# Moving the per-slot row copy and the final residual add of the expert phase from the scalar and vector engines to GpSimd

A Trainium2 kernel in raw Bass, reviewed for correctness before it was run.

## The reference

~~~python
import numpy as np
import jax
import jax.numpy as jnp
def _softmax(x, axis=-1):
    return jax.nn.softmax(x, axis=axis)
def _gelu(x):
    return jax.nn.gelu(x, approximate=True)
def _silu(x):
    return jax.nn.silu(x)
def _sigmoid(x):
    return jax.nn.sigmoid(x)
def _layernorm(x, axis=-1, eps=1e-05):
    m = jnp.mean(x, axis=axis, keepdims=True)
    v = jnp.var(x, axis=axis, keepdims=True)
    return (x - m) / jnp.sqrt(v + eps)
def _scatter_add(tgt, idx, src, axis=0):
    return tgt.at[idx].add(src)
def _segment_sum(src, seg, n):
    return jax.ops.segment_sum(src, seg, n)
kernel_name = 'mk_adaln_d1_jaxref_r8_eeecfd'
def setup_inputs(seed: int=0):
    np.random.seed(seed)
    _w = jnp.asarray
    def _L0_attn_setup():
        import jax, jax.numpy as jnp
        import numpy as np
        B, L, E, H = (2, 512, 128, 16)
        D = E // H
        CHUNK = 32
        def _linear_attention(x, W_qkv, W_out):
            Bz, Lz, Ez = x.shape
            scale = D ** (-0.5)
            qkv = x @ W_qkv.T
            qkv = qkv.reshape(Bz, Lz, 3, H, D).transpose(2, 0, 3, 1, 4)
            q, k, v = (qkv[0], qkv[1], qkv[2])
            q = (jax.nn.elu(q) + 1.0) * scale
            k = jax.nn.elu(k) + 1.0
            nc = Lz // CHUNK
            def to_chunks(t):
                return t.reshape(Bz, H, nc, CHUNK, D).transpose(2, 0, 1, 3, 4)
            qc, kc, vc = (to_chunks(q), to_chunks(k), to_chunks(v))
            causal = jnp.tril(jnp.ones((CHUNK, CHUNK), dtype=x.dtype))
            def step(carry, inp):
                S, Z = carry
                qi, ki, vi = inp
                attn = jnp.einsum('bhld,bhmd->bhlm', qi, ki) * causal
                num = jnp.einsum('bhlm,bhme->bhle', attn, vi) + jnp.einsum('bhld,bhde->bhle', qi, S)
                den = attn.sum(-1) + jnp.einsum('bhld,bhd->bhl', qi, Z)
                S = S + jnp.einsum('bhmd,bhme->bhde', ki, vi)
                Z = Z + ki.sum(axis=2)
                return ((S, Z), (num, den))
            S0 = jnp.zeros((Bz, H, D, D), dtype=x.dtype)
            Z0 = jnp.zeros((Bz, H, D), dtype=x.dtype)
            _, (num, den) = jax.lax.scan(step, (S0, Z0), (qc, kc, vc))
            num = num.transpose(1, 2, 0, 3, 4).reshape(Bz, H, Lz, D)
            den = den.transpose(1, 2, 0, 3).reshape(Bz, H, Lz)
            den = jnp.maximum(den, 1e-06)
            out = num / den[..., None]
            out = out.transpose(0, 2, 1, 3).reshape(Bz, Lz, Ez)
            return out @ W_out.T
        key = jax.random.key(seed)
        k1, k2, k3 = jax.random.split(key, 3)
        x = jax.random.normal(k1, (B, L, E), dtype=jnp.float32)
        W_qkv = jax.random.normal(k2, (3 * E, E), dtype=jnp.float32) * 0.02
        W_out = jax.random.normal(k3, (E, E), dtype=jnp.float32) * 0.02
        return {'x': x, 'W_qkv': W_qkv, 'W_out': W_out}
    _L0_attn_in = _L0_attn_setup()
    def _L0_ffn_setup():
        import jax, jax.numpy as jnp
        import numpy as np
        HIDDEN = 128
        NUM_EXPERTS = 8
        TOP_K = 2
        B, S = (2, 256)
        key = jax.random.key(seed)
        k1, k2, k3, k4, k5 = jax.random.split(key, 5)
        d, dff, E = (HIDDEN, 4 * HIDDEN, NUM_EXPERTS)
        x = jax.random.normal(k1, (B, S, d), dtype=jnp.float32)
        W1 = jax.random.normal(k2, (E, d, dff), dtype=jnp.float32) * (1.0 / np.sqrt(d))
        b1 = jax.random.normal(k3, (E, dff), dtype=jnp.float32) * 0.01
        W2 = jax.random.normal(k4, (E, dff, d), dtype=jnp.float32) * (1.0 / np.sqrt(dff))
        b2 = jax.random.normal(k5, (E, d), dtype=jnp.float32) * 0.01
        return {'x': x, 'W1': W1, 'b1': b1, 'W2': W2, 'b2': b2}
    _L0_ffn_in = _L0_ffn_setup()
    _L0_c = _w((lambda *s: np.random.randn(*s).astype(np.float32) * 0.05)(2, 128))
    _L0_wmod = _w((lambda *s: np.random.randn(*s).astype(np.float32) * 0.05)(128, 6 * 128) * 128 ** (-0.5))
    _d = {'L0_attn_x': _L0_attn_in['x'], 'L0_attn_W_qkv': _L0_attn_in['W_qkv'], 'L0_attn_W_out': _L0_attn_in['W_out'], 'L0_ffn_W1': _L0_ffn_in['W1'], 'L0_ffn_b1': _L0_ffn_in['b1'], 'L0_ffn_W2': _L0_ffn_in['W2'], 'L0_ffn_b2': _L0_ffn_in['b2'], 'L0_c': _L0_c, 'L0_wmod': _L0_wmod}
    _x0 = _d['L0_attn_x']
    _d['L0_attn_x'] = jax.random.normal(jax.random.fold_in(jax.random.key(seed), 1), (2, 1024, 128), dtype=_x0.dtype)
    del _x0
    return _d
def reference(L0_attn_x, L0_attn_W_qkv, L0_attn_W_out, L0_ffn_W1, L0_ffn_b1, L0_ffn_W2, L0_ffn_b2, L0_c, L0_wmod):
    def _L0_attn_ref(x, W_qkv, W_out):
        import jax, jax.numpy as jnp
        import numpy as np
        B, L, E, H = (2, 512, 128, 16)
        D = E // H
        CHUNK = 32
        def _linear_attention(x, W_qkv, W_out):
            Bz, Lz, Ez = x.shape
            scale = D ** (-0.5)
            qkv = x @ W_qkv.T
            qkv = qkv.reshape(Bz, Lz, 3, H, D).transpose(2, 0, 3, 1, 4)
            q, k, v = (qkv[0], qkv[1], qkv[2])
            q = (jax.nn.elu(q) + 1.0) * scale
            k = jax.nn.elu(k) + 1.0
            nc = Lz // CHUNK
            def to_chunks(t):
                return t.reshape(Bz, H, nc, CHUNK, D).transpose(2, 0, 1, 3, 4)
            qc, kc, vc = (to_chunks(q), to_chunks(k), to_chunks(v))
            causal = jnp.tril(jnp.ones((CHUNK, CHUNK), dtype=x.dtype))
            def step(carry, inp):
                S, Z = carry
                qi, ki, vi = inp
                attn = jnp.einsum('bhld,bhmd->bhlm', qi, ki) * causal
                num = jnp.einsum('bhlm,bhme->bhle', attn, vi) + jnp.einsum('bhld,bhde->bhle', qi, S)
                den = attn.sum(-1) + jnp.einsum('bhld,bhd->bhl', qi, Z)
                S = S + jnp.einsum('bhmd,bhme->bhde', ki, vi)
                Z = Z + ki.sum(axis=2)
                return ((S, Z), (num, den))
            S0 = jnp.zeros((Bz, H, D, D), dtype=x.dtype)
            Z0 = jnp.zeros((Bz, H, D), dtype=x.dtype)
            _, (num, den) = jax.lax.scan(step, (S0, Z0), (qc, kc, vc))
            num = num.transpose(1, 2, 0, 3, 4).reshape(Bz, H, Lz, D)
            den = den.transpose(1, 2, 0, 3).reshape(Bz, H, Lz)
            den = jnp.maximum(den, 1e-06)
            out = num / den[..., None]
            out = out.transpose(0, 2, 1, 3).reshape(Bz, Lz, Ez)
            return out @ W_out.T
        return _linear_attention(x, W_qkv, W_out)
    def _L0_ffn_ref(x, W1, b1, W2, b2):
        import jax, jax.numpy as jnp
        import numpy as np
        HIDDEN = 128
        NUM_EXPERTS = 8
        TOP_K = 2
        B, S = (2, 256)
        Bm, Sm, d = x.shape
        E = W1.shape[0]
        x_flat = x.reshape(-1, d)
        h = jnp.mod(x_flat[:, :TOP_K].sum(axis=1).astype(jnp.int32), E)
        sel = jnp.stack([h, jnp.mod(h + 1, E)], axis=1)
        def step(acc, params):
            e, W1e, b1e, W2e, b2e = params
            w = jnp.any(sel == e, axis=1).astype(x.dtype) / TOP_K
            y = jnp.maximum(x_flat @ W1e + b1e, 0.0) @ W2e + b2e
            return (acc + w[:, None] * y, None)
        init = jnp.zeros_like(x_flat)
        out_flat, _ = jax.lax.scan(step, init, (jnp.arange(E), W1, b1, W2, b2))
        return out_flat.reshape(Bm, Sm, d)
    x = L0_attn_x
    mod = (_silu(L0_c) @ L0_wmod).reshape(L0_c.shape[0], 6, 1, -1)
    sa, ca, ga, sb, cb, gb = (mod[:, 0], mod[:, 1], mod[:, 2], mod[:, 3], mod[:, 4], mod[:, 5])
    ga = (2 * (ga >= 0) - 1) * jnp.maximum(jnp.abs(ga), 0.25)
    gb = (2 * (gb >= 0) - 1) * jnp.maximum(jnp.abs(gb), 0.25)
    h = _layernorm(x, axis=-1) * (1 + ca) + sa
    x = x + ga * _L0_attn_ref(h, L0_attn_W_qkv, L0_attn_W_out)
    h = _layernorm(x, axis=-1) * (1 + cb) + sb
    x = x + gb * _L0_ffn_ref(h, L0_ffn_W1, L0_ffn_b1, L0_ffn_W2, L0_ffn_b2)
    return x
_drawn_inputs = setup_inputs
def setup_inputs(seed=0):
    import zlib
    import numpy as np
    out = dict(_drawn_inputs(seed))
    spreads = {}
    factors = {'L0_attn_W_qkv': 8.0, 'L0_attn_W_out': 8.0, 'L0_ffn_b1': 45.216, 'L0_ffn_b2': 32.261}
    for name, (base, spread) in spreads.items():
        noise = np.random.default_rng([zlib.crc32(name.encode()), seed]).standard_normal(out[name].shape)
        drawn = base * np.exp(spread * noise) if base else spread * noise
        out[name] = jnp.asarray(drawn.astype(out[name].dtype))
    for name, factor in factors.items():
        out[name] = (out[name] * factor).astype(out[name].dtype)
    return out
~~~

## The kernel before

This version passed the check below.

Parts that the change does not touch are left out, as marked.

~~~python
from contextlib import ExitStack
import concourse.bass as bass
from concourse import mybir
F32 = mybir.dt.float32
F16 = mybir.dt.float16
I32 = mybir.dt.int32
ALU = mybir.AluOpType
ACT = mybir.ActivationFunctionType
AX = mybir.AxisListType
P = 128
B, L, E = 2, 1024, 128
HEADS = 16
D = E // HEADS
CHUNK = 32
HALF = 4
HALVES = L // (P * HALF)
STEPS = B * HALVES
TILES = B * L // P
CPT = P // CHUNK
CPH = HALF * CPT
HG = P // CHUNK
GROUPS = HEADS // HG
GW = HG * D + HG
NUM = HG * D
OW = GROUPS * GW
EXPERTS = 8
FF = 512
FC = FF // P
SLOTS = TILES + EXPERTS - 1
PLACES = TILES
NO_PLACE = EXPERTS * PLACES
LN_EPS = 1e-5
SCALE = float(D) ** -0.5
RSQRT_SEED = float(0x5F3759DF)
W = HALF * P
SPREAD = 32.0
def build(nc, x_d, wqkv_d, wout_d, w1_d, b1_d, w2_d, b2_d, c_d, wmod_d, out_d):
    rows_d = nc.dram_tensor("rows_x1_h2", (B * L, 2 * E), F32, kind="Internal").ap()
    with ExitStack() as ctx:
        def sb(name, shape, dtype=F32):
            return ctx.enter_context(nc.sbuf_tensor(name, [P, *shape], dtype))
        def sem(name):
            return ctx.enter_context(nc.semaphore(name))
        ps = ctx.enter_context(nc.psum_tensor("ps", [P, 8, 512], F32))
# ... lines 45 to 71 left out
        part_i = sb("part_i", [1], I32)
        part_f = sb("part_f", [1])
        part_far = sb("part_far", [1])
        part_i2 = sb("part_i2", [3], I32)
# ... lines 76 to 80 left out
        den_mask = sb("den_mask", [HG])
        def two(name, shape, dtype=F32):
            return [sb(f"{name}{h}", shape, dtype) for h in range(2)]
        def one(name, shape, dtype=F32):
# ... lines 85 to 93 left out
        rs_b = sb("rs_b", [TILES])
        xn = two("xn", [HALF, E])
        part_a = sb("part_a", [5 * W + CPH * HG * CHUNK])
        h_t, e_q, e_k, k_t, e_kt_rows = [[part_a[:, k * W:(k + 1) * W]] * 2 for k in range(5)]
# ... lines 98 to 102 left out
        q_t = [arena[:, h * W:(h + 1) * W] for h in range(2)]
        q_hi = two("q_hi", [W], F16)
        q_lo = two("q_lo", [W], F16)
        k_hi = one("k_hi", [W], F16)
        k_lo = one("k_lo", [W], F16)
        kx_all = sb("kx_all", [2, 2, CPH, HG, CHUNK], F16)
        kx_hi = [kx_all[:, 0, h, :, :, :] for h in range(2)]
        kx_lo = [kx_all[:, 1, h, :, :, :] for h in range(2)]
        k_tok = two("k_tok", [HALF, P])
        v_tok = two("v_tok", [HALF, GROUPS, GW])
        vx = [arena[:, 2 * W + h * CPH * OW:2 * W + (h + 1) * CPH * OW]
              .rearrange("p (c g n) -> p c g n", c=CPH, g=GROUPS) for h in range(2)]
# ... lines 115 to 117 left out
        b2 = part[0][:, :, :, :].rearrange("p t c o -> p (t c o)")[:, 0:(EXPERTS + 1) * E] \
            .rearrange("p (e d) -> p e d", d=E)
        state = two("state", [HALF + 1, OW])
        den = two("den", [HEADS])
        rden = two("rden", [HEADS])
        heads_out = one("heads_out", [HALF, E])
        a_t = one("a_t", [W])
# ... lines 125 to 128 left out
        gate_sgn = a_t[0][:, :].rearrange("p (b k e) -> p b k e", b=B, k=2)
        rt_s = two("rt_s", [2 * HALF])
        rt_t = two("rt_t", [2 * HALF])
        rt_i = two("rt_i", [2 * HALF], I32)
        rt_f = two("rt_f", [2 * HALF])
        rt_m = two("rt_m", [2 * HALF])
        rt_g = sb("rt_g", [TILES])
        rt_r = two("rt_r", [2 * HALF])
        rt_k = two("rt_k", [2 * HALF])
        rt_i2 = sb("rt_i2", [2 * HALF], I32)
        rt_i3 = sb("rt_i3", [2 * HALF], I32)
        onehot = sb("onehot", [TILES, EXPERTS], F16)
        earlier = sb("earlier", [STEPS - 1, EXPERTS], F16)
        rank_sb = sb("rank_sb", [HALF, EXPERTS])
        rank8 = two("rank8", [2 * HALF, EXPERTS])
        oh_place = two("oh_place", [2 * HALF, P], F16)
        oh_token = two("oh_token", [2 * HALF, P], F16)
        table = sb("table", [P])
        table16 = sb("table16", [P], F16)
        total = sb("total", [EXPERTS])
        tot_i = sb("tot_i", [EXPERTS], I32)
        tiles_of = sb("tiles_of", [EXPERTS])
        ends = two("ends", [EXPERTS])
        passed = sb("passed", [SLOTS, EXPERTS])
        weighed = sb("weighed", [SLOTS, EXPERTS])
        slot_g = sb("slot_g", [SLOTS])
        slot_b = sb("slot_b", [SLOTS])
        slot_c = sb("slot_c", [SLOTS])
        slot_gi = sb("slot_gi", [SLOTS], I32)
        slot_gm = sb("slot_gm", [SLOTS], I32)
        pick = sb("pick", [SLOTS], F16)
        tok_f = sb("tok_f", [SLOTS])
        tok_e = sb("tok_e", [SLOTS])
        src_f = sb("src_f", [SLOTS])
        src_i = sb("src_i", [SLOTS], I32)
        dst_f = sb("dst_f", [SLOTS])
        dst_i = sb("dst_i", [SLOTS], I32)
        second = sb("second", [SLOTS])
        first = sb("first", [SLOTS])
        got = arena[:, :].rearrange("p (n a e) -> p n a e", n=SLOTS, a=2)
        h_row = two("h_row", [E])
        h_hi = two("h_hi", [P], F16)
        h_lo = two("h_lo", [P], F16)
        w1_now = [flat[:, k * 2 * FF:(k + 1) * 2 * FF].bitcast(F16).rearrange("p (x a f) -> p x a f", x=2, a=2)
                  for k in range(2)]
        hid = [part[0][:, :, :, :].rearrange("p t c o -> p (t c o)")[:, k * 2 * FF:(k + 1) * 2 * FF]
               .rearrange("p (x c t) -> p x c t", x=2, c=FC) for k in range(2)]
        b2_now = kx_all[:, :, :, :, :, :].rearrange("p a h c k m -> p (a h c k m)").bitcast(F32)[:, 0:SLOTS * E] \
            .rearrange("p (n e) -> p n e", n=SLOTS)
        b1_now = sb("b1_now", [SLOTS, 2 * FC])
        y_b = sb("y_b", [E])
        gate_a = two("gate_a", [E])
        gate_b = sb("gate_b", [E])
        y_g = sb("y_g", [E])
        done = got[:, :, 0, :]
        in_small = sem("in_small")
        in_x0 = sem("in_x0")
        in_x = sem("in_x")
        in_w1 = sem("in_w1")
        in_w2 = sem("in_w2")
        in_b2 = sem("in_b2")
        const = sem("const")
        masks = sem("masks")
        setup_pe = sem("setup_pe")
        setup_act = sem("setup_act")
        setup_dve = sem("setup_dve")
        dve_cols = sem("dve_cols")
        dve_gates = sem("dve_gates")
        dve_stats = sem("dve_stats")
        b2_ready = sem("b2_ready")
        dve_xn = sem("dve_xn")
        pool_xn = sem("pool_xn")
        pe_xT = sem("pe_xT")
        pe_q = sem("pe_q")
        pe_k = sem("pe_k")
        pe_vT = sem("pe_vT")
        pe_kv = sem("pe_kv")
        pe_vx = sem("pe_vx")
        pe_qk = sem("pe_qk")
        pe_ds = sem("pe_ds")
        pe_o = sem("pe_o")
        pe_aT = sem("pe_aT")
        pe_y = sem("pe_y")
        pe_rank = sem("pe_rank")
        pe_perm = sem("pe_perm")
        act_h = sem("act_h")
        act_eq = sem("act_eq")
        act_ek = sem("act_ek")
        act_vTx = sem("act_vTx")
        act_vt = sem("act_vt")
        act_qhi = sem("act_qhi")
        act_khi = sem("act_khi")
        act_kx = sem("act_kx")
        act_vx = sem("act_vx")
        act_aT = sem("act_aT")
        act_rank = sem("act_rank")
        dve_q = sem("dve_q")
        dve_k = sem("dve_k")
        dve_kt = sem("dve_kt")
        dve_qlo = sem("dve_qlo")
        dve_klo = sem("dve_klo")
        dve_kx = sem("dve_kx")
        dve_at = sem("dve_at")
        dve_sm = sem("dve_sm")
        dve_st = sem("dve_st")
        dve_ao = sem("dve_ao")
        dve_x1 = sem("dve_x1")
        dve_h2 = sem("dve_h2")
        dve_perm = sem("dve_perm")
        pool_oh = sem("pool_oh")
        pool_v = sem("pool_v")
        dve_oh = sem("dve_oh")
        dve_v = sem("dve_v")
        dve_run = sem("dve_run")
        pe_total = sem("pe_total")
        dve_pick = sem("dve_pick")
        pe_slots = sem("pe_slots")
        dve_slots = sem("dve_slots")
        rows_out = sem("rows_out")
        gathered_even = sem("gathered_even")
        gathered_odd = sem("gathered_odd")
        gathered = (gathered_even, gathered_odd)
        act_row = sem("act_row")
        pe_hT = sem("pe_hT")
        act_hT = sem("act_hT")
        pool_w1 = sem("pool_w1")
        act_w1hi = sem("act_w1hi")
        pool_w1lo = sem("pool_w1lo")
        act_bias = sem("act_bias")
        dve_w1 = sem("dve_w1")
        dve_hlo = sem("dve_hlo")
        pe_w1 = sem("pe_w1")
        act_hid = sem("act_hid")
        act_hid2 = sem("act_hid2")
        dve_hid = sem("dve_hid")
        act_gate = sem("act_gate")
        pe_y2 = sem("pe_y2")
        y_free = sem("y_free")
        dve_done = sem("dve_done")
        scattered = sem("scattered")
        turns = sem("turns")
        def wait_alone(eng, semaphore, value):
            eng.wait_ge(semaphore, value)
            eng.sem_inc(turns, 1)
        TURNS = range(-1, STEPS + 1)
        def parts_of(u):
            return u + 1 < STEPS, 0 <= u < STEPS, u > 0
        def banks_of(s):
            return (3, 2, 0, 1, 5) if s == 0 else (3, 2, 3, 2, 3)
        block = ctx.enter_context(nc.Block())
        @block.sync
        def _(sp):
            with nc.allow_non_contiguous_dma(reason="rows of experts"):
                sp.dma_start(x_all[:, 0:HALF, :], x_d[0:W, :].rearrange("(t p) e -> p t e", p=P)).then_inc(in_x0, 16)
                sp.dma_start(c_rows[0:B, :], c_d).then_inc(in_small, 16)
                sp.dma_start(wqkv[:, :, :], wqkv_d.rearrange("(g o) e -> o g e", o=P)).then_inc(in_small, 16)
                sp.dma_start(wmod[:, :], wmod_d).then_inc(in_small, 16)
                sp.dma_start(wout[:, :], wout_d).then_inc(in_small, 16)
                sp.dma_start(b1_rows[0:EXPERTS * FC, :], b1_d.rearrange("e (c p) -> (e c) p", p=P)).then_inc(in_small, 16)
                sp.dma_start(x_all[:, HALF:, :], x_d[W:, :].rearrange("(t p) e -> p t e", p=P)).then_inc(in_x, 16)
                sp.dma_start(b2[:, 0:EXPERTS, :], b2_d.rearrange("e d -> (e d)").partition_broadcast(P)
                             .rearrange("p (e d) -> p e d", d=E)).then_inc(in_b2, 16)
                sp.dma_start(b2[:, EXPERTS, :], b2_d[0, :].partition_broadcast(P)).then_inc(in_b2, 16)
                w1_v = w1_d.rearrange("e d f -> d e f")
                w2_v = w2_d.rearrange("e (c p) d -> p e c d", p=P)
                for e in range(EXPERTS):
                    sp.dma_start(w1[:, e, :], w1_v[:, e, :]).then_inc(in_w1, 16)
                    sp.dma_start(w2[:, e, :, :], w2_v[:, e, :, :]).then_inc(in_w2, 16)
                sp.dma_start(w1[:, EXPERTS, :], w1_v[:, 0, :]).then_inc(in_w1, 16)
                sp.dma_start(w2[:, EXPERTS, :, :], w2_v[:, 0, :, :]).then_inc(in_w2, 16)
                for s in range(STEPS):
                    sp.wait_ge(dve_h2, s + 1)
                    if s:
                        sp.wait_ge(rows_out, 16 * s)
                    sp.dma_start(rows_d[s * W:(s + 1) * W, :].rearrange("(t p) c -> p t c", p=P),
                                 rows[s % 2][:, :, :, :].rearrange("p t a e -> p t (a e)")).then_inc(rows_out, 16)
                sp.wait_ge(rows_out, 16 * STEPS)
        @block.gpsimd
        def _(pool):
# ... lines 308 to 314 left out
            g.iota(part_i[:, :], pattern=[[1, 1]], base=0, channel_multiplier=1)
            g.iota(part_f[:, :], pattern=[[1, 1]], base=0, channel_multiplier=1, **imprecise)
            g.iota(token1[:, :], pattern=[[P, TILES]], base=1, channel_multiplier=1, **imprecise)
            g.iota(col_head[:, :, 0:NUM].rearrange("p g (h d) -> p g h d", d=D),
# ... lines 319 to 399 left out
                    g.tensor_scalar(oh_place[0][:, j, :], iota_row[:, :], t[:, j:j + 1], None, ALU.is_equal)
                    last = g.tensor_scalar(oh_token[0][:, j, :], iota_row[:, :], k[:, j:j + 1],
                                           token1[:, tile:tile + 1], ALU.is_equal, ALU.mult)
                return last
            def norm_x(s):
                if s >= 2:
                    pool.wait_ge(pe_xT, s - 1)
                for j in range(HALF):
                    t = s * HALF + j
                    last = g.tensor_scalar(xn[s % 2][:, j, :], x_all[:, t, :], mean_var[:, t, 0:1], rstd[:, t:t + 1],
                                           ALU.subtract, ALU.mult)
                last.then_inc(pool_xn, 1)
            pool.wait_ge(in_x, 16)
            pool.wait_ge(dve_stats, 1)
            norm_x(1)
            norm_x(2)
            pool.wait_ge(in_w1, 16 * (EXPERTS + 1))
            g.tensor_scalar(w1[:, :, :], w1[:, :, :], SPREAD, None, ALU.mult).then_inc(pool_w1, 1)
            for c in range(STEPS - 2):
                pool.wait_ge(dve_h2, c + 1)
                expert_of(c).then_inc(pool_oh, 1)
                if c == 0:
                    norm_x(3)
            for c in range(STEPS - 2):
                pool.wait_ge(act_rank, c + 1)
                if c:
                    pool.wait_ge(pe_perm, c)
                place_of(c).then_inc(pool_v, 1)
            pool.wait_ge(act_w1hi, 1)
            g.tensor_tensor(w1_parts[:, :, 1, :], w1[:, :, :], w1_parts[:, :, 0, :], ALU.subtract).then_inc(pool_w1lo, 1)
            pool.wait_ge(rows_out, 16 * STEPS)
            pool.wait_ge(dve_slots, 1)
            def gather(n):
                if n >= 2:
                    pool.wait_ge(gathered[n % 2], 16 * (n // 2))
                g.indirect_dma_start(out=got[:, n, :, :].rearrange("p a e -> p (a e)"), out_offset=None,
                                     in_=rows_d, in_offset=bass.IndirectOffsetOnAxis(ap=src_i[:, n:n + 1], axis=0)
                                     ).then_inc(gathered[n % 2], 16)
            ahead = 4
            for n in range(ahead):
                gather(n)
            for n in range(SLOTS):
                if n + ahead < SLOTS:
                    gather(n + ahead)
                pool.wait_ge(dve_done, n + 1)
                g.indirect_dma_start(out=out_d, out_offset=bass.IndirectOffsetOnAxis(ap=dst_i[:, n:n + 1], axis=0),
                                     in_=done[:, n, :], in_offset=None, bounds_check=B * L - 1, oob_is_err=False
                                     ).then_inc(scattered, 16)
            pool.wait_ge(scattered, 16 * SLOTS)
        @block.scalar
        def _(act):
            a = nc.scalar
            act.wait_ge(setup_pe, 1)
            a.activation(silu_tmp[:, :], ps[:, 0, 0:B], ACT.Exp, scale=-1.0)
            a.activation(c_t[:, :], ps[:, 0, 0:B], ACT.Copy).then_inc(setup_act, 1)
            a.activation(w_t[:, :], ps[:, 1, 0:3 * E], ACT.Copy)
            a.activation(wo_t[:, :], ps[:, 2, 0:E], ACT.Copy)
            a.activation(b1[:, 0:EXPERTS * FC], ps[:, 3, 0:EXPERTS * FC], ACT.Copy, scale=SPREAD ** 2)
            a.activation(b1[:, EXPERTS * FC:], ps[:, 3, 0:FC], ACT.Copy, scale=SPREAD ** 2).then_inc(setup_act, 1)
            act.wait_ge(dve_cols, 1)
            def spread_values(s, f):
                act.wait_ge(pe_vx, s * CPT + f + 1)
                a.activation(vx[s % 2][:, 4 * f:4 * f + 4, :, 0:NUM].rearrange("p c g n -> p (c g) n"),
                             ps[:, 2 + f % 2, :].rearrange("p (c n) -> p c n", n=NUM), ACT.Copy).then_inc(act_vx, 1)
            def high_parts(s):
                act.wait_ge(dve_q, s + 1)
                a.activation(q_hi[s % 2][:, :], q_t[s % 2][:, :], ACT.Copy, scale=SPREAD).then_inc(act_qhi, 1)
                act.wait_ge(dve_k, s + 1)
                a.activation(k_hi[s % 2][:, :], k_t[s % 2][:, :], ACT.Copy, scale=SPREAD).then_inc(act_khi, 1)
            for u in TURNS:
                has_a, has_b, has_c = parts_of(u)
                s, h, b = u + 1, (u + 1) % 2, (u + 1) // HALVES
                c = u - 1
                if has_c and has_b:
                    act.wait_ge(pe_aT, c + 1)
                    if c == 0:
                        act.wait_ge(dve_gates, 1)
                    a.activation(a_t[0][:, :], ps[:, 6, :], ACT.Copy).then_inc(act_aT, 1)
                elif has_c:
                    for n in range(2):
                        act.wait_ge(pe_aT, c + 1 + n)
                        a.activation(a_t[0][:, n * 2 * P:(n + 1) * 2 * P], ps[:, 2 - 2 * n, 0:2 * P],
                                     ACT.Copy).then_inc(act_aT, 1)
                if has_a:
                    act.wait_ge(pe_xT, s + 1)
# ... lines 485 to 504 left out
                    for k in range(HG):
                        last = a.activation(vx_t[h][:, :, k, :], ps[:, bank_v, :].rearrange("p (c m) -> p c m", m=CHUNK),
                                            ACT.Copy, scale=head_mask[:, k:k + 1])
                    last.then_inc(act_vTx, 1)
                    if s:
                        high_parts(s)
                    for n in range(2):
                        kv = ps[:, bank_kv[n], :].rearrange("p (t c) -> p t c", t=2)
                        two_tiles = slice(2 * n, 2 * n + 2)
                        act.wait_ge(pe_kv, 2 * s + n + 1)
                        if s:
                            act.wait_ge(dve_kt, 2 * s - 1 + n)
                        a.activation(e_kt[h][:, two_tiles, :], kv[:, :, 0:P], ACT.Exp)
                        a.activation(k_tok[h][:, two_tiles, :], kv[:, :, 0:P], ACT.Relu)
                        for t in range(2):
                            last = a.activation(v_tok[h][:, 2 * n + t, :, 0:NUM],
                                                kv[:, t, P:].rearrange("p (g c) -> p g c", g=GROUPS), ACT.Copy)
                        last.then_inc(act_vt, 1)
                if u == 3:
                    act.wait_ge(pool_w1, 1)
                    act.wait_ge(dve_kt, 2 * STEPS)
                    a.activation(w1_parts[:, :, 0, :], w1[:, :, :], ACT.Copy).then_inc(act_w1hi, 1)
                if u >= 2 and u - 2 < STEPS - 2:
                    act.wait_ge(pe_rank, u - 1)
                    if u > 2:
                        act.wait_ge(pool_v, u - 2)
                    a.activation(rank_sb[:, :, :].rearrange("p t e -> p (t e)"), ps[:, 6, 0:HALF * EXPERTS],
                                 ACT.Copy).then_inc(act_rank, 1)
                if has_a:
                    spread_values(s, 0)
                    spread_values(s, 1)
                    if s:
                        act.wait_ge(dve_klo, s + 1)
                        for k in range(HG):
                            last = a.activation(kx_lo[h][:, :, k, :],
                                                k_lo[h][:, :].rearrange("p (c m) -> p c m", m=CHUNK),
                                                ACT.Copy, scale=head_mask[:, k:k + 1])
                        last.then_inc(act_kx, 1)
                    spread_values(s, 2)
                    spread_values(s, 3)
            def stage_biases(n):
                expert = act.value_load(slot_gm[0:1, bass.ds(n, 1)], min_val=0, max_val=EXPERTS - 1)
                a.activation(b1_now[:, bass.ds(n, 1), :].rearrange("p a c -> p (a c)"),
                             b1[:, bass.ds(expert * FC, 2 * FC)], ACT.Copy)
                a.activation(b2_now[:, bass.ds(n, 1), :].rearrange("p a e -> p (a e)"),
                             b2_pair[:, bass.ds(expert, 1), :].rearrange("p a e -> p (a e)"), ACT.Copy).then_inc(act_bias, 1)
            def row(n, k):
                a.activation(h_row[k][:, :], got[:, bass.ds(n, 1), 1, :].rearrange("p a e -> p (a e)"),
                             ACT.Copy).then_inc(act_row, 1)
            def column(k):
                a.activation(h_hi[k][:, :], ps[:, 6 + k, 0:P], ACT.Copy, scale=SPREAD).then_inc(act_hT, 1)
            def relu_first(n, k):
                for c in range(FC):
                    last = a.activation(hid[k][:, 0, c, :], ps[:, 2 * k, c * P:(c + 1) * P], ACT.Relu,
                                        bias=b1_now[:, bass.ds(n, 1), c])
                last.then_inc(act_hid, 1)
            def relu_second(n):
                for c in range(FC):
                    last = a.activation(hid[0][:, 1, c, :], ps[:, 1, c * P:(c + 1) * P], ACT.Relu,
                                        bias=b1_now[:, bass.ds(n, 1), FC + c])
                last.then_inc(act_hid2, 1)
            def gate_second(n, k):
                act.wait_ge(y_free, n + 1)
                a.activation(gate_a[k][:, :], gates[:, 1, 1, :], ACT.Copy, scale=second[:, bass.ds(n, 1)]
                             ).then_inc(act_gate, 1)
            act.wait_ge(dve_slots, 1)
            act.wait_ge(b2_ready, 1)
            stage_biases(0)
            for n in range(2):
                act.wait_ge(gathered[n], 16)
                row(n, n)
                act.wait_ge(pe_hT, n + 1)
                column(n)
            stage_biases(1)
            act.drain()
            with act.Fori(0, SLOTS // 2 - 1) as i:
                for k in range(2):
                    n = i * 2 + k
                    wait_alone(act, gathered[k], i * 16 + 32)
                    row(n + 2, k)
                    wait_alone(act, pe_w1, n * 2 + 1)
                    relu_first(n, k)
                    stage_biases(n + 2)
                    wait_alone(act, pe_w1, n * 2 + 2)
                    if k == 0:
                        relu_second(n)
                    wait_alone(act, pe_hT, n + 3)
                    column(k)
                    gate_second(n, k)
            for n in range(SLOTS - SLOTS % 2 - 2, SLOTS):
                k = n % 2
                if n + 2 < SLOTS:
                    act.wait_ge(gathered[k], 16 * (n // 2 + 2))
                    row(n + 2, k)
                act.wait_ge(pe_w1, 2 * n + 1)
                relu_first(n, k)
                act.wait_ge(pe_w1, 2 * n + 2)
                if k == 0:
                    relu_second(n)
                if n + 2 < SLOTS:
                    stage_biases(n + 2)
                    act.wait_ge(pe_hT, n + 3)
                    column(k)
                gate_second(n, k)
        @block.vector
        def _(dve):
            v = nc.vector
            order = dve.drain
            def statistics(src, stats_of, means):
                for j, x in enumerate(src):
                    v.bn_stats(out=stats_of[:, j, :], in_=x)
                order()
                for j in range(len(src)):
                    v.bn_aggr(out=means[:, j, :], in_=stats_of[:, j, :])
                order()
            def root_seed(means, r, x):
                v.tensor_scalar(x, means[:, :, 1], LN_EPS, None, ALU.add)
                order()
                v.tensor_scalar(r.bitcast(I32), x.bitcast(I32), -0.5, RSQRT_SEED, ALU.mult, ALU.add)
                order()
            def root_steps(r, x, steps):
                ra, rb = rs_a[:, 0:x.shape[1]], rs_b[:, 0:x.shape[1]]
                for _ in range(steps):
                    v.scalar_tensor_tensor(ra, r, -0.5, x, ALU.mult, ALU.mult)
                    order()
                    v.tensor_tensor(rb, ra, r, ALU.mult)
                    order()
                    v.scalar_tensor_tensor(r, rb, 1.5, r, ALU.add, ALU.mult)
                    order()
            dve.wait_ge(in_x0, 16)
            statistics([x_all[:, j, :] for j in range(HALF)], stats, mean_var)
            root_seed(mean_var[:, 0:HALF, :], rstd[:, 0:HALF], var[:, 0:HALF])
# ... lines 637 to 657 left out
            v.tensor_copy(part_f2[:, :], part_i2[:, :])
            v.tensor_scalar(part_far[:, :], part_f[:, :], float(2 * B * L), None, ALU.add)
            order()
            v.tensor_scalar(den_mask[:, :], iota_row[:, 0:HG], part_f2[:, 2:3], None, ALU.is_equal)
# ... lines 662 to 913 left out
            order()
            v.tensor_scalar(pick[:, :], slot_c[:, :], part_f[:, 0:1], None, ALU.is_equal).then_inc(dve_pick, 1)
            dve.wait_ge(pe_slots, 1)
            v.tensor_copy(tok_f[:, :], ps[:, 2, 0:SLOTS])
            order()
            v.tensor_scalar(tok_e[:, :], tok_f[:, :], 0.5, part_far[:, 0:1], ALU.is_lt, ALU.mult)
            v.tensor_scalar(src_f[:, :], tok_f[:, :], -1.0, 0.0, ALU.add, ALU.max)
            v.tensor_scalar(second[:, :], tok_f[:, :], L + 0.5, None, ALU.is_gt)
            v.tensor_scalar(first[:, :], tok_f[:, :], L + 0.5, None, ALU.is_lt)
            order()
            v.tensor_copy(src_i[:, :], src_f[:, :])
            v.tensor_tensor(dst_f[:, :], tok_e[:, :], src_f[:, :], ALU.add)
            order()
            v.tensor_copy(dst_i[:, :], dst_f[:, :]).then_inc(dve_slots, 1)
            order()
            v.memset(den[0][:, :], 0.0).then_inc(y_free, 2)
            def stage_w1(n, k):
                expert = dve.value_load(slot_gm[0:1, bass.ds(n, 1)], min_val=0, max_val=EXPERTS - 1)
                v.tensor_copy(w1_now[k][:, :, :, :], w1_parts[:, bass.ds(expert, 2), :, :]).then_inc(dve_w1, 1)
            def low_part(n, k):
                dve.wait_ge(act_hT, n + 1)
                v.scalar_tensor_tensor(h_lo[k][:, :], ps[:, 6 + k, 0:P], SPREAD, h_hi[k][:, :], ALU.mult,
                                       ALU.subtract).then_inc(dve_hlo, 1)
            def relu_second(n):
                dve.wait_ge(act_bias, n + 1)
                dve.wait_ge(pe_w1, n * 2 + 2)
                for c in range(FC):
                    last = v.tensor_scalar(hid[1][:, 1, c, :], ps[:, 3, c * P:(c + 1) * P],
                                           b1_now[:, bass.ds(n, 1), FC + c], 0.0, ALU.add, ALU.max)
                last.then_inc(dve_hid, 1)
            def finish(n, k):
                dve.wait_ge(act_gate, n + 1)
                v.scalar_tensor_tensor(gate_b[:, :], gates[:, 0, 1, :], first[:, bass.ds(n, 1)], gate_a[k][:, :],
                                       ALU.mult, ALU.add)
                dve.wait_ge(pe_y2, n + 1)
                v.scalar_tensor_tensor(y_b[:, :], ps[:, 4 + k, 0:E], 1.0 / SPREAD ** 2,
                                       b2_now[:, bass.ds(n, 1), :].rearrange("p a e -> p (a e)"),
                                       ALU.mult, ALU.add).then_inc(y_free, 1)
                order()
                v.tensor_tensor(y_g[:, :], y_b[:, :], gate_b[:, :], ALU.mult)
                order()
                x1 = got[:, bass.ds(n, 1), 0, :].rearrange("p a e -> p (a e)")
                v.tensor_tensor(x1, y_g[:, :], x1, ALU.add).then_inc(dve_done, 1)
            def slot(n, k):
                dve.wait_ge(pe_w1, n * 2 + 2)
                stage_w1(n + 2, k)
                low_part(n + 2, k)
                if k == 0:
                    relu_second(n + 1)
                finish(n, k)
            dve.wait_ge(pool_w1lo, 1)
            dve.wait_ge(pe_y, STEPS + 1)
            for n in range(2):
                stage_w1(n, n)
                low_part(n, n)
            unrolled = 4
            turns_full = (SLOTS - 2) // unrolled
            with dve.Fori(0, turns_full) as i:
                for m in range(unrolled):
                    slot(i * unrolled + m, m % 2)
            for n in range(turns_full * unrolled, SLOTS):
                k = n % 2
                if n + 2 < SLOTS:
                    slot(n, k)
                else:
                    if k == 0 and n + 1 < SLOTS:
                        relu_second(n + 1)
                    finish(n, k)
        @block.tensor
        def _(pe):
            def mm(out, lhsT, rhs, start=True, stop=True, **k):
                return nc.tensor.matmul(out, lhsT, rhs, start=start, stop=stop, **k)
            def tr(out, src, n=P):
                return nc.tensor.transpose(out, src, ident[0:n, 0:n])
            pe.wait_ge(const, 1)
            pe.wait_ge(in_small, 80)
            tr(ps[:, 0, 0:B], c_rows[0:B, :], B)
            for k in range(3):
                tr(ps[:, 1, k * P:(k + 1) * P], wqkv[:, k, :])
            tr(ps[:, 2, 0:P], wout[:, :])
            tr(ps[:, 3, 0:EXPERTS * FC], b1_rows[0:EXPERTS * FC, :], EXPERTS * FC).then_inc(setup_pe, 1)
# ... lines 995 to 1181 left out
                        outputs(u, j)
                        if has_a and j < 2:
                            spread(s, 2 + j)
                        if u == STEPS - 1 and j >= 1:
                            outputs_transposed(u, j - 1)
                if u == STEPS - 1:
                    outputs_transposed(u, HALF - 1)
            pe.wait_ge(pool_v, 2)
            places(7, 0, HALF)
            pe.wait_ge(dve_oh, 1)
            ranks(6, (STEPS - 2) * HALF, 2 * HALF, STEPS - 2)
            mm(ps[:, 5, 0:EXPERTS], ones[:, :], earlier[:, STEPS - 2, :], stop=False)
            for t in range((STEPS - 2) * HALF, TILES):
                last = mm(ps[:, 5, 0:EXPERTS], ones[:, :], onehot[:, t, :], start=False, stop=(t == TILES - 1))
            last.then_inc(pe_total, 1)
            pe.wait_ge(dve_v, 1)
            places(4, 1, 2 * HALF)
            pe.wait_ge(dve_pick, 1)
            mm(ps[:, 2, 0:SLOTS], table16[:, :], pick[:, :]).then_inc(pe_slots, 1)
            def row_transposed(k):
                tr(ps[:, 6 + k, 0:P], h_row[k][:, :]).then_inc(pe_hT, 1)
            def hidden(k):
                for x in range(2):
                    for c in range(FC):
                        o, cs = ps[:, 2 * k + x, c * P:(c + 1) * P], slice(c * P, (c + 1) * P)
                        mm(o, w1_now[k][:, x, 0, cs], h_hi[k][:, :], stop=False)
                        mm(o, w1_now[k][:, x, 0, cs], h_lo[k][:, :], start=False, stop=False)
                        last = mm(o, w1_now[k][:, x, 1, cs], h_hi[k][:, :], start=False)
                    last.then_inc(pe_w1, 1)
            def second_layer(k, x, expert):
                for c in range(FC):
                    last = mm(ps[:, 4 + k, 0:E], hid[k][:, x, c, :],
                              w2[:, bass.ds(expert + x, 1), c, :].rearrange("p a e -> p (a e)"),
                              start=(x == 0 and c == 0), stop=(x == 1 and c == FC - 1))
                return last
            pe.wait_ge(in_w2, 16 * (EXPERTS + 1))
            pe.wait_ge(dve_slots, 1)
            for k in range(2):
                pe.wait_ge(act_row, k + 1)
                row_transposed(k)
            pe.wait_ge(dve_w1, 1)
            pe.wait_ge(dve_hlo, 1)
            hidden(0)
            def slot(n, k, pair):
                expert = pe.value_load(slot_gm[0:1, bass.ds(n, 1)], min_val=0, max_val=EXPERTS - 1)
                pe.wait_ge(act_row, n + 3)
                row_transposed(k)
                pe.wait_ge(dve_w1, n + 2)
                pe.wait_ge(dve_hlo, n + 2)
                hidden(1 - k)
                pe.wait_ge(y_free, n + 1)
                pe.wait_ge(act_hid, n + 1)
                second_layer(k, 0, expert)
                pe.wait_ge(dve_hid if k else act_hid2, pair + 1)
                second_layer(k, 1, expert).then_inc(pe_y2, 1)
            with pe.Fori(0, SLOTS // 2 - 1) as i:
                slot(i * 2, 0, i)
                slot(i * 2 + 1, 1, i)
            for n in range(SLOTS - SLOTS % 2 - 2, SLOTS):
                k = n % 2
                expert = pe.value_load(slot_gm[0:1, n:n + 1], min_val=0, max_val=EXPERTS - 1)
                if n + 2 < SLOTS:
                    pe.wait_ge(act_row, n + 3)
                    row_transposed(k)
                if n + 1 < SLOTS:
                    pe.wait_ge(dve_w1, n + 2)
                    pe.wait_ge(dve_hlo, n + 2)
                    hidden(1 - k)
                pe.wait_ge(y_free, n + 1)
                pe.wait_ge(act_hid, n + 1)
                second_layer(k, 0, expert)
                pe.wait_ge(dve_hid if k else act_hid2, n // 2 + 1)
                second_layer(k, 1, expert).then_inc(pe_y2, 1)
_INS = ["L0_attn_x", "L0_attn_W_qkv", "L0_attn_W_out", "L0_ffn_W1", "L0_ffn_b1", "L0_ffn_W2", "L0_ffn_b2",
        "L0_c", "L0_wmod"]
def kernel(**inputs):
    import numpy as np
    import concourse.bacc as bacc
    from concourse.bass_utils import run_bass_kernel_spmd
    nc = bacc.Bacc("TRN2", target_bir_lowering=False, num_devices=1)
    arrays, aps = {}, []
    for name in _INS:
        a = np.ascontiguousarray(inputs[name])
        if name == "L0_attn_x":
            a = a.reshape(B * L, E)
        arrays[f"in_{name}"] = a
        aps.append(nc.dram_tensor(f"in_{name}", a.shape, mybir.dt.from_np(a.dtype), kind="ExternalInput").ap())
    out = nc.dram_tensor("out_rows", (B * L, E), F32, kind="ExternalOutput").ap()
    build(nc, *aps, out)
    r = run_bass_kernel_spmd(nc, [arrays], core_ids=[0])
    return r.results[0]["out_rows"].reshape(B, L, E)
~~~

## The change

The expert phase handles 23 slots. In each slot ScalarE copied the gathered row for the transpose, and VectorE finished with a gate multiply and a residual add. The change gives the row copy and the residual add to GpSimd, which otherwise only issues gathers and scatters in this phase. VectorE stops after the gate multiply and writes a double-buffered `y_g`. `pool_row`, `dve_gated` and `gated_free` carry the handshakes, with rows prepared three slots ahead and gathers four ahead.

~~~diff
--- before.py
+++ after.py
@@ -178,9 +178,9 @@
         b1_now = sb("b1_now", [SLOTS, 2 * FC])
         y_b = sb("y_b", [E])
         gate_a = two("gate_a", [E])
         gate_b = sb("gate_b", [E])
-        y_g = sb("y_g", [E])
+        y_g = two("y_g", [E])
         done = got[:, :, 0, :]
         in_small = sem("in_small")
         in_x0 = sem("in_x0")
         in_x = sem("in_x")
@@ -247,9 +247,9 @@
         rows_out = sem("rows_out")
         gathered_even = sem("gathered_even")
         gathered_odd = sem("gathered_odd")
         gathered = (gathered_even, gathered_odd)
-        act_row = sem("act_row")
+        pool_row = sem("pool_row")
         pe_hT = sem("pe_hT")
         act_hT = sem("act_hT")
         pool_w1 = sem("pool_w1")
         act_w1hi = sem("act_w1hi")
@@ -263,9 +263,10 @@
         dve_hid = sem("dve_hid")
         act_gate = sem("act_gate")
         pe_y2 = sem("pe_y2")
         y_free = sem("y_free")
-        dve_done = sem("dve_done")
+        dve_gated = sem("dve_gated")
+        gated_free = sem("gated_free")
         scattered = sem("scattered")
         turns = sem("turns")
         def wait_alone(eng, semaphore, value):
             eng.wait_ge(semaphore, value)
@@ -434,15 +435,27 @@
                     pool.wait_ge(gathered[n % 2], 16 * (n // 2))
                 g.indirect_dma_start(out=got[:, n, :, :].rearrange("p a e -> p (a e)"), out_offset=None,
                                      in_=rows_d, in_offset=bass.IndirectOffsetOnAxis(ap=src_i[:, n:n + 1], axis=0)
                                      ).then_inc(gathered[n % 2], 16)
+            def row(n):
+                pool.wait_ge(gathered[n % 2], 16 * (n // 2 + 1))
+                if n >= 2:
+                    pool.wait_ge(pe_hT, n - 1)
+                g.tensor_copy(h_row[n % 2][:, :], got[:, n, 1, :]).then_inc(pool_row, 1)
+            g.memset(part_f[:, :], 0.0).then_inc(gated_free, 2)
             ahead = 4
-            for n in range(ahead):
-                gather(n)
+            gather(0)
+            for n in range(ahead - 1):
+                gather(n + 1)
+                row(n)
             for n in range(SLOTS):
+                if n + ahead - 1 < SLOTS:
+                    row(n + ahead - 1)
                 if n + ahead < SLOTS:
                     gather(n + ahead)
-                pool.wait_ge(dve_done, n + 1)
+                pool.wait_ge(dve_gated, n + 1)
+                g.tensor_tensor(done[:, n, :], y_g[n % 2][:, :], got[:, n, 0, :], ALU.add).then_inc(gated_free, 1)
+                pool.wait_ge(gated_free, n + 3)
                 g.indirect_dma_start(out=out_d, out_offset=bass.IndirectOffsetOnAxis(ap=dst_i[:, n:n + 1], axis=0),
                                      in_=done[:, n, :], in_offset=None, bounds_check=B * L - 1, oob_is_err=False
                                      ).then_inc(scattered, 16)
             pool.wait_ge(scattered, 16 * SLOTS)
@@ -547,11 +560,8 @@
                 a.activation(b1_now[:, bass.ds(n, 1), :].rearrange("p a c -> p (a c)"),
                              b1[:, bass.ds(expert * FC, 2 * FC)], ACT.Copy)
                 a.activation(b2_now[:, bass.ds(n, 1), :].rearrange("p a e -> p (a e)"),
                              b2_pair[:, bass.ds(expert, 1), :].rearrange("p a e -> p (a e)"), ACT.Copy).then_inc(act_bias, 1)
-            def row(n, k):
-                a.activation(h_row[k][:, :], got[:, bass.ds(n, 1), 1, :].rearrange("p a e -> p (a e)"),
-                             ACT.Copy).then_inc(act_row, 1)
             def column(k):
                 a.activation(h_hi[k][:, :], ps[:, 6 + k, 0:P], ACT.Copy, scale=SPREAD).then_inc(act_hT, 1)
             def relu_first(n, k):
                 for c in range(FC):
@@ -570,19 +580,15 @@
             act.wait_ge(dve_slots, 1)
             act.wait_ge(b2_ready, 1)
             stage_biases(0)
             for n in range(2):
-                act.wait_ge(gathered[n], 16)
-                row(n, n)
                 act.wait_ge(pe_hT, n + 1)
                 column(n)
             stage_biases(1)
             act.drain()
             with act.Fori(0, SLOTS // 2 - 1) as i:
                 for k in range(2):
                     n = i * 2 + k
-                    wait_alone(act, gathered[k], i * 16 + 32)
-                    row(n + 2, k)
                     wait_alone(act, pe_w1, n * 2 + 1)
                     relu_first(n, k)
                     stage_biases(n + 2)
                     wait_alone(act, pe_w1, n * 2 + 2)
@@ -592,11 +598,8 @@
                     column(k)
                     gate_second(n, k)
             for n in range(SLOTS - SLOTS % 2 - 2, SLOTS):
                 k = n % 2
-                if n + 2 < SLOTS:
-                    act.wait_ge(gathered[k], 16 * (n // 2 + 2))
-                    row(n + 2, k)
                 act.wait_ge(pe_w1, 2 * n + 1)
                 relu_first(n, k)
                 act.wait_ge(pe_w1, 2 * n + 2)
                 if k == 0:
@@ -949,12 +952,10 @@
                 v.scalar_tensor_tensor(y_b[:, :], ps[:, 4 + k, 0:E], 1.0 / SPREAD ** 2,
                                        b2_now[:, bass.ds(n, 1), :].rearrange("p a e -> p (a e)"),
                                        ALU.mult, ALU.add).then_inc(y_free, 1)
                 order()
-                v.tensor_tensor(y_g[:, :], y_b[:, :], gate_b[:, :], ALU.mult)
-                order()
-                x1 = got[:, bass.ds(n, 1), 0, :].rearrange("p a e -> p (a e)")
-                v.tensor_tensor(x1, y_g[:, :], x1, ALU.add).then_inc(dve_done, 1)
+                dve.wait_ge(gated_free, n + 1)
+                v.tensor_tensor(y_g[k][:, :], y_b[:, :], gate_b[:, :], ALU.mult).then_inc(dve_gated, 1)
             def slot(n, k):
                 dve.wait_ge(pe_w1, n * 2 + 2)
                 stage_w1(n + 2, k)
                 low_part(n + 2, k)
@@ -1216,16 +1217,16 @@
                 return last
             pe.wait_ge(in_w2, 16 * (EXPERTS + 1))
             pe.wait_ge(dve_slots, 1)
             for k in range(2):
-                pe.wait_ge(act_row, k + 1)
+                pe.wait_ge(pool_row, k + 1)
                 row_transposed(k)
             pe.wait_ge(dve_w1, 1)
             pe.wait_ge(dve_hlo, 1)
             hidden(0)
             def slot(n, k, pair):
                 expert = pe.value_load(slot_gm[0:1, bass.ds(n, 1)], min_val=0, max_val=EXPERTS - 1)
-                pe.wait_ge(act_row, n + 3)
+                pe.wait_ge(pool_row, n + 3)
                 row_transposed(k)
                 pe.wait_ge(dve_w1, n + 2)
                 pe.wait_ge(dve_hlo, n + 2)
                 hidden(1 - k)
@@ -1240,9 +1241,9 @@
             for n in range(SLOTS - SLOTS % 2 - 2, SLOTS):
                 k = n % 2
                 expert = pe.value_load(slot_gm[0:1, n:n + 1], min_val=0, max_val=EXPERTS - 1)
                 if n + 2 < SLOTS:
-                    pe.wait_ge(act_row, n + 3)
+                    pe.wait_ge(pool_row, n + 3)
                     row_transposed(k)
                 if n + 1 < SLOTS:
                     pe.wait_ge(dve_w1, n + 2)
                     pe.wait_ge(dve_hlo, n + 2)
~~~

## The check

The check is the build for the chip, then a run in the instruction-level simulator with its race detector on. The run must end, and the outputs must be finite and agree with the reference within bounds. The ways it can end:

A. it passes
B. a data race: two accesses to the same memory (SBUF, PSUM or DRAM) that nothing orders, a PSUM bank conflict among them
C. a semaphore race: a wait that different increments can meet, or an increment or clear that is not ordered with a wait and can change what the wait sees
D. deadlock or hang: instructions wait on each other for ever, whether the build finds the cycle, the simulator stops, or the run times out
E. NaN or inf turns up in an output or on the way
F. wrong values: finite, but they differ from the reference by more than the check allows
G. a read of memory that was never written or still holds another tile's data, or an access out of bounds
H. the build refuses the kernel: no space, an operand or instruction that the hardware rules do not allow, or a check of the builder such as low-precision accumulation
I. the chip stops the program with an error

## The review, before the run

Constants: SLOTS = 16 + 8 - 1 = 23 and STEPS = 4. The ScalarE and PE loops cover n = 0..19, and so does the VectorE loop (5 turns of 4). The tails cover 20..22.

**`gated_free`.** `g.memset(part_f...)` adds 2 and each GpSimd add adds 1, so the value after add(m) is m+3.
- VectorE's `dve.wait_ge(gated_free, n + 1)` passes at once for n = 0 and 1. For n ≥ 2 it needs add(n-2), the last reader of `y_g[n % 2]`.
- GpSimd's `pool.wait_ge(gated_free, n + 3)` is exactly add(n), so the scatter reads finished bytes.
- All increments come from one engine, and add(0) follows the memset through VectorE's handshake. No wait can be met by the wrong increment.

**`dve_gated`.** There is one increment per `finish`, 23 in all. GpSimd waits for n+1 before reading `y_g[n % 2]`. The parity agrees, because VectorE's k is m % 2 with n = 4i + m.

**`pool_row` and `h_row`.** Rows 0..2 are copied in the prologue, and rows 3..22 by `row(n + ahead - 1)`, 23 in total. PE waits for k+1 and then n+3, which is row n+2; the last wait is 23 at n = 20. Reuse of `h_row[n % 2]` is guarded by `pool.wait_ge(pe_hT, n - 1)`, the transpose of row n-2.

**`gathered`.** gather(n) waits for gather(n-2), so each parity has one gather in flight. row(n) waits for 16·(n//2+1), which only gather n can complete. add(n) follows row(n) on GpSimd, so its read of `got[:, n, 0, :]` is ordered as well.

**Deadlock.** PE slot n needs row(n+2), which GpSimd reaches after add(n-2). That needs finish(n-2), hence `pe_y2` = n-1 from PE slot n-2. VectorE's waits for `act_hT` n+1 and `pe_w1` 2n in slot n-2 are also met by PE slot n-2. First trips: slots 0 and 1 need rows 2 and 3, which need only transposes 0 and 1. There is no cycle.

**Edges lost with `act_row`.** It told PE that ScalarE had finished slot n-1.
- hidden(n+1) overwrites the banks of hidden(n-1). PE already waited for `act_hid` n, and for `act_hid2` or `dve_hid`, in slot n-1.
- Banks 6 and 7: PE waited for `dve_hlo` n+1 in slot n-1, and that follows both `column` and `low_part` of row n.
- Prologue: hidden(0) follows `dve_hlo`, hence `act_hT`, hence all earlier ScalarE reads. The rank reads of bank 6 reach PE through `pool_v`.
- ScalarE's bias read-after-write: `stage_biases(n+2)` still precedes the `column` whose semaphore chain reaches the later `relu_first`. `act.drain()` stays for `stage_biases(1)`.

**`part_f` memset.** The last visible reader is `pick`, which completes before `dve_slots`, and GpSimd has waited for that. No visible later code reads it.

**Least trusted place.** The removed `order()` also separated the multiply's reads of single-buffered `y_b` and `gate_b` from the next slot's writes. At n = 21 to 22 the write of `gate_b` now follows the multiply with no drain. This is only a write-after-read inside one in-order engine. The Trainium skill's VectorE page says the next op does not start until the pipe empties, and its measured hazard is read-after-write. The read-after-write pairs here, `y_b` and `gate_b` into the multiply, keep their `order()`. A detector that flags same-engine write-after-read would object, but nothing suggests it does.

**Space and rules.** The second `y_g` costs 512 bytes per partition. The heavy aliasing shows SBUF is well used, and the omitted allocations prevent an exact sum. There is one more semaphore in total. The GpSimd operands of the row copy and the add are all SBUF, fp32 and [128, 128].

**Numerics.** It is the same fp32 copy and add on another engine, and every operand has been written.

Chances: A 79%, B 9%, C 2%, D 3%, E 1%, F 1%, G 1%, H 3%, I 1%.

Forecast: A

## The result

The version failed with a data race.

~~~text
RaceCondition: Single-core race (core 0)
WRITE(gate_b) without proper synchronization with prior op READ(gate_b) which is DVE instruction #414, but this WRITE is only synchronized with DVE instructions through #413.
Prior Instruction I-1940 : DVE TensorTensor wait:S[gated_free]>=R[DVE_tmp_1887] out=[dt.float32@y_g0_set:[[128, 128], [1, 128]]] in=[dt.float32@y_b_set:[[128, 128], [1, 128]], dt.float32@gate_b_set:[[128, 128], [1, 128]]] op=AluOpType.mult  update:S[dve_gated]++1
Current Instruction I-1967 : DVE TensorScalarPtr out=[dt.float32@gate_b_set:[[128, 128], [1, 128]]] in=[dt.float32@gates_set+128:[[512, 128], [1, 128]], dt.float32@first_set:R[DVE_tmp_1970][[23, 128], [1, 1]], dt.float32@gate_a1_set:[[128, 128], [1, 128]]] op0=AluOpType.mult reverse0=False op1=AluOpType.add reverse1=False apply_transpose=False is_tensor_scalar_addr=False is_scalar_tensor_tensor=True is_tensor_tensor_scan=False negate_second_output=False 
~~~

## The repair

A later version passed the same check. Against the failing version:

~~~diff
--- before.py
+++ after.py
@@ -170,21 +170,21 @@
         h_hi = two("h_hi", [P], F16)
         h_lo = two("h_lo", [P], F16)
         w1_now = [flat[:, k * 2 * FF:(k + 1) * 2 * FF].bitcast(F16).rearrange("p (x a f) -> p x a f", x=2, a=2)
                   for k in range(2)]
         hid = [part[0][:, :, :, :].rearrange("p t c o -> p (t c o)")[:, k * 2 * FF:(k + 1) * 2 * FF]
                .rearrange("p (x c t) -> p x c t", x=2, c=FC) for k in range(2)]
         b2_now = kx_all[:, :, :, :, :, :].rearrange("p a h c k m -> p (a h c k m)").bitcast(F32)[:, 0:SLOTS * E] \
             .rearrange("p (n e) -> p n e", n=SLOTS)
         b1_now = sb("b1_now", [SLOTS, 2 * FC])
-        y_b = sb("y_b", [E])
+        y_b = two("y_b", [E])
         gate_a = two("gate_a", [E])
-        gate_b = sb("gate_b", [E])
+        gate_b = two("gate_b", [E])
         y_g = two("y_g", [E])
         done = got[:, :, 0, :]
         in_small = sem("in_small")
         in_x0 = sem("in_x0")
         in_x = sem("in_x")
         in_w1 = sem("in_w1")
         in_w2 = sem("in_w2")
         in_b2 = sem("in_b2")
         const = sem("const")
@@ -940,27 +940,27 @@
             def relu_second(n):
                 dve.wait_ge(act_bias, n + 1)
                 dve.wait_ge(pe_w1, n * 2 + 2)
                 for c in range(FC):
                     last = v.tensor_scalar(hid[1][:, 1, c, :], ps[:, 3, c * P:(c + 1) * P],
                                            b1_now[:, bass.ds(n, 1), FC + c], 0.0, ALU.add, ALU.max)
                 last.then_inc(dve_hid, 1)
             def finish(n, k):
                 dve.wait_ge(act_gate, n + 1)
-                v.scalar_tensor_tensor(gate_b[:, :], gates[:, 0, 1, :], first[:, bass.ds(n, 1)], gate_a[k][:, :],
+                v.scalar_tensor_tensor(gate_b[k][:, :], gates[:, 0, 1, :], first[:, bass.ds(n, 1)], gate_a[k][:, :],
                                        ALU.mult, ALU.add)
                 dve.wait_ge(pe_y2, n + 1)
-                v.scalar_tensor_tensor(y_b[:, :], ps[:, 4 + k, 0:E], 1.0 / SPREAD ** 2,
+                v.scalar_tensor_tensor(y_b[k][:, :], ps[:, 4 + k, 0:E], 1.0 / SPREAD ** 2,
                                        b2_now[:, bass.ds(n, 1), :].rearrange("p a e -> p (a e)"),
                                        ALU.mult, ALU.add).then_inc(y_free, 1)
                 order()
                 dve.wait_ge(gated_free, n + 1)
-                v.tensor_tensor(y_g[k][:, :], y_b[:, :], gate_b[:, :], ALU.mult).then_inc(dve_gated, 1)
+                v.tensor_tensor(y_g[k][:, :], y_b[k][:, :], gate_b[k][:, :], ALU.mult).then_inc(dve_gated, 1)
             def slot(n, k):
                 dve.wait_ge(pe_w1, n * 2 + 2)
                 stage_w1(n + 2, k)
                 low_part(n + 2, k)
                 if k == 0:
                     relu_second(n + 1)
                 finish(n, k)
             dve.wait_ge(pool_w1lo, 1)
             dve.wait_ge(pe_y, STEPS + 1)
~~~

## Which parts matter

Each of these was run through the same check:

- only the part of the repair at lines 949 to 952 (from `v.scalar_tensor_tensor(gate_b[:, :], gates[:, 0, 1, :], first[:, bass.`) of the failing version: was refused by the build ("IndexError: too many indices for AP: access pattern is 1-dimensional, but 2 were indexed /   line 612, in build: @block.vector /   line 974, in _: slot(i * unrolled + m, m % 2)")
- only the part of the repair at lines 957 to 957 (from `v.tensor_tensor(y_g[k][:, :], y_b[:, :], gate_b[:, :], ALU.mult).then_`) of the failing version: was refused by the build ("IndexError: too many indices for AP: access pattern is 1-dimensional, but 2 were indexed /   line 612, in build: @block.vector /   line 974, in _: slot(i * unrolled + m, m % 2)")
- the repair without its part at lines 179 to 181 (from `y_b = sb("y_b", [E])`) of the failing version: was refused by the build ("IndexError: too many indices for AP: access pattern is 1-dimensional, but 2 were indexed /   line 612, in build: @block.vector /   line 974, in _: slot(i * unrolled + m, m % 2)")

## Why

**The fault.** `finish` ends with

`v.tensor_tensor(y_g[k][:, :], y_b[:, :], gate_b[:, :], ALU.mult).then_inc(dve_gated, 1)`

and nothing drains VectorE after it. The next slot's `finish` begins by writing the same single buffer:

`v.scalar_tensor_tensor(gate_b[:, :], gates[:, 0, 1, :], first[:, bass.ds(n, 1)], gate_a[k][:, :],`

In the version before, an `order()` stood after the multiply, ahead of the residual add. It was there because the add read `y_g`. It also completed the multiply's reads of `y_b` and `gate_b` before the next slot wrote them. When the add moved to GpSimd, that `order()` went with it.

**How the message arises.** The prior operation is the multiply into `y_g0`, so k = 0. The current one reads `gate_a1`, so k = 1. The wait on `gated_free` and the index into `first` are both registers, so the pair lies in the body of `dve.Fori(0, turns_full)`. It is the first even-to-odd pair of slots, slot 0 to slot 1.

The multiply is DVE #414, and the write is ordered only after DVE instructions through #413. That fits the last drain being the `order()` just before the multiply.

**No wait supplies the edge instead.** Take the multiply of slot n and the `gate_b` write of slot n+1.
- `pe_w1` and `act_hT` depend on PE and ScalarE. The furthest row involved is n+3. GpSimd copies it at its loop index n, before `pool.wait_ge(dve_gated, n + 1)`. At that point GpSimd has seen the multiplies only through slot n-1.
- `act_gate` n+2 follows `y_free` n+2. Two of those counts come from the memset, so this shows the `y_b` writes through slot n-1.

The write of `y_b` in slot n+1 has the same gap. `pe_y2` n+2 rests on the same row and on the same `y_free` count. The tool stopped at `gate_b`, which is written first.

**The repair.** It turns `y_b` and `gate_b` into pairs indexed by k. The multiply of slot n reads copy k, and that copy is next written in slot n+2. Slot n+1's `finish` runs `order()` in between, after the multiply of slot n in VectorE's stream. The write is therefore ordered by a drain. This is a cure and does not merely hide the report. It adds no drain.

**What the parts show.** Each partial version was refused with the same `IndexError`, because the two declarations and the `[k]` uses must change together. These runs therefore say nothing about which buffer matters. That doubling `gate_b` alone would leave a report on `y_b` follows from the code but was not run. One `order()` at the end of `finish`, with single buffers kept, should also restore the ordering (not run). The `y_g` pair, the `pool_row` rename and `gated_free` are unchanged by the repair, and the repaired version passes with them.

## On a chip

Harm on a chip is doubtful, and nothing shown measures this case. The Trainium skill's "VectorE: DVE Perf Modes" page reports stale data for a same-engine read-after-write, removed by one intervening DVE op. Here the order is write-after-read, and the code puts `stage_w1` and `low_part` between the two operations everywhere except from slot 20 to slot 21 and from slot 21 to slot 22, where the tail calls `finish` directly.

## The review in hindsight

The review found the place. "Least trusted place" says the removed `order()` had also separated the reads of `y_b` and `gate_b` from the next slot's writes. It then gave B 9% and forecast A.

The wrong step is "This is only a write-after-read inside one in-order engine", closed by "A detector that flags same-engine write-after-read would object, but nothing suggests it does." That assumed the detector treats issue order on VectorE as ordering. The code before gave that no support, although both `order()` calls there were also needed for read-after-write pairs. In its `finish`, every reuse of a single buffer had an `order()` between the last read and the next write: `y_b` and `gate_b` through the second one, `y_g` through the next slot's first one. The change removed exactly one of these protections.

The support taken from the VectorE page was partial. The same page says that a next op which is not held starts earlier.

The review also named just one pair of slots for the missing drain, "At n = 21 to 22". `stage_w1`, `low_part` and `relu_second` contain no drain, so it is missing between the slots of one loop turn too, and from slot 20 to slot 21. The reported pair is inside the loop.

The semaphore counts, the deadlock trace and the GpSimd handshakes drew no complaint from the repaired version's run.

## What to carry to other kernels

When an instruction moves to another engine and takes a drain with it, list every buffer that the drain protected, including those that earlier instructions read and the next trip writes. Here the race detector reported a VectorE write after a VectorE read that had neither a drain nor a semaphore path between them, so issue order alone does not close the suspicion. Double-buffering worked here because a drain falls once in each trip and the copy's next write is two trips away. In another kernel, check for each copy that a semaphore wait that covers its last read, on any engine, lies between that read and its next write; a drain alone serves only where the same engine makes both the read and the write.
